# FFN weight input stored chunk by chunk and re-laid through DRAM scratch by DMAs on the Activation queue during the attention phase

A Trainium2 kernel in raw Bass, reviewed for correctness before it was run.

## The reference

~~~python
import numpy as np
import jax
import jax.numpy as jnp
def _softmax(x, axis=-1):
    return jax.nn.softmax(x, axis=axis)
def _gelu(x):
    return jax.nn.gelu(x, approximate=True)
def _silu(x):
    return jax.nn.silu(x)
def _sigmoid(x):
    return jax.nn.sigmoid(x)
def _layernorm(x, axis=-1, eps=1e-05):
    m = jnp.mean(x, axis=axis, keepdims=True)
    v = jnp.var(x, axis=axis, keepdims=True)
    return (x - m) / jnp.sqrt(v + eps)
def _scatter_add(tgt, idx, src, axis=0):
    return tgt.at[idx].add(src)
def _segment_sum(src, seg, n):
    return jax.ops.segment_sum(src, seg, n)
kernel_name = 'mk_seq_postln_d1_jaxref_r4_3ed2c7'
def setup_inputs(seed: int=0):
    np.random.seed(seed)
    _w = jnp.asarray
    def _L0_attn_setup():
        import jax, jax.numpy as jnp
        import numpy as np
        N_EMBD = 512
        N_HEADS = 16
        HEAD_DIM = N_EMBD // N_HEADS
        THETA = 10000.0
        def _rope_tables(seq_len, head_dim):
            inv = 1.0 / THETA ** (jnp.arange(0, head_dim, 2, dtype=jnp.float32) / head_dim)
            pos = jnp.arange(seq_len, dtype=jnp.float32)
            freqs = jnp.outer(pos, inv)
            return (jnp.cos(freqs)[None, :, None, :], jnp.sin(freqs)[None, :, None, :])
        def _apply_rope(t, cos, sin):
            B, S, H, D = t.shape
            tr = t.reshape(B, S, H, D // 2, 2)
            x0, x1 = (tr[..., 0], tr[..., 1])
            r0 = x0 * cos - x1 * sin
            r1 = x0 * sin + x1 * cos
            return jnp.stack([r0, r1], axis=-1).reshape(B, S, H, D)
        key = jax.random.key(seed)
        ks = jax.random.split(key, 9)
        B, S, E = (4, 512, N_EMBD)
        scale = 1.0 / np.sqrt(E)
        inp = {'x': jax.random.normal(ks[0], (B, S, E), dtype=jnp.float32), 'Wq': jax.random.normal(ks[1], (E, E), dtype=jnp.float32) * scale, 'bq': jnp.zeros((E,), dtype=jnp.float32), 'Wk': jax.random.normal(ks[2], (E, E), dtype=jnp.float32) * scale, 'bk': jnp.zeros((E,), dtype=jnp.float32), 'Wv': jax.random.normal(ks[3], (E, E), dtype=jnp.float32) * scale, 'bv': jnp.zeros((E,), dtype=jnp.float32), 'Wo': jax.random.normal(ks[4], (E, E), dtype=jnp.float32) * scale, 'bo': jnp.zeros((E,), dtype=jnp.float32)}
        return inp
    _L0_attn_in = _L0_attn_setup()
    def _L0_ffn_setup():
        import jax, jax.numpy as jnp
        import numpy as np
        HIDDEN = 512
        INTER = 1408
        B, S = (2, 512)
        def _ternary(key, shape):
            return jax.random.randint(key, shape, -1, 2).astype(jnp.float32)
        key = jax.random.key(seed)
        ks = jax.random.split(key, 7)
        x = jax.random.normal(ks[0], (B, S, HIDDEN), dtype=jnp.float32)
        gate_w = _ternary(ks[1], (INTER, HIDDEN))
        up_w = _ternary(ks[2], (INTER, HIDDEN))
        down_w = _ternary(ks[3], (HIDDEN, INTER))
        gate_s = jax.random.uniform(ks[4], (INTER,), minval=0.01, maxval=0.1, dtype=jnp.float32)
        up_s = jax.random.uniform(ks[5], (INTER,), minval=0.01, maxval=0.1, dtype=jnp.float32)
        down_s = jax.random.uniform(ks[6], (HIDDEN,), minval=0.01, maxval=0.1, dtype=jnp.float32)
        return {'x': x, 'gate_w': gate_w, 'up_w': up_w, 'down_w': down_w, 'gate_s': gate_s, 'up_s': up_s, 'down_s': down_s}
    _L0_ffn_in = _L0_ffn_setup()
    _d = {'L0_attn_x': _L0_attn_in['x'], 'L0_attn_Wq': _L0_attn_in['Wq'], 'L0_attn_bq': _L0_attn_in['bq'], 'L0_attn_Wk': _L0_attn_in['Wk'], 'L0_attn_bk': _L0_attn_in['bk'], 'L0_attn_Wv': _L0_attn_in['Wv'], 'L0_attn_bv': _L0_attn_in['bv'], 'L0_attn_Wo': _L0_attn_in['Wo'], 'L0_attn_bo': _L0_attn_in['bo'], 'L0_ffn_gate_w': _L0_ffn_in['gate_w'], 'L0_ffn_up_w': _L0_ffn_in['up_w'], 'L0_ffn_down_w': _L0_ffn_in['down_w'], 'L0_ffn_gate_s': _L0_ffn_in['gate_s'], 'L0_ffn_up_s': _L0_ffn_in['up_s'], 'L0_ffn_down_s': _L0_ffn_in['down_s']}
    _x0 = _d['L0_attn_x']
    _d['L0_attn_x'] = jax.random.normal(jax.random.fold_in(jax.random.key(seed), 1), (8, 1024, 512), dtype=_x0.dtype)
    del _x0
    return _d
def reference(L0_attn_x, L0_attn_Wq, L0_attn_bq, L0_attn_Wk, L0_attn_bk, L0_attn_Wv, L0_attn_bv, L0_attn_Wo, L0_attn_bo, L0_ffn_gate_w, L0_ffn_up_w, L0_ffn_down_w, L0_ffn_gate_s, L0_ffn_up_s, L0_ffn_down_s):
    def _L0_attn_ref(x, Wq, bq, Wk, bk, Wv, bv, Wo, bo):
        import jax, jax.numpy as jnp
        import numpy as np
        N_EMBD = 512
        N_HEADS = 16
        HEAD_DIM = N_EMBD // N_HEADS
        THETA = 10000.0
        def _rope_tables(seq_len, head_dim):
            inv = 1.0 / THETA ** (jnp.arange(0, head_dim, 2, dtype=jnp.float32) / head_dim)
            pos = jnp.arange(seq_len, dtype=jnp.float32)
            freqs = jnp.outer(pos, inv)
            return (jnp.cos(freqs)[None, :, None, :], jnp.sin(freqs)[None, :, None, :])
        def _apply_rope(t, cos, sin):
            B, S, H, D = t.shape
            tr = t.reshape(B, S, H, D // 2, 2)
            x0, x1 = (tr[..., 0], tr[..., 1])
            r0 = x0 * cos - x1 * sin
            r1 = x0 * sin + x1 * cos
            return jnp.stack([r0, r1], axis=-1).reshape(B, S, H, D)
        B, S, E = x.shape
        H, D = (N_HEADS, HEAD_DIM)
        q = (x @ Wq.T + bq).reshape(B, S, H, D)
        k = (x @ Wk.T + bk).reshape(B, S, H, D)
        v = (x @ Wv.T + bv).reshape(B, S, H, D)
        cos, sin = _rope_tables(S, D)
        q = _apply_rope(q, cos, sin)
        k = _apply_rope(k, cos, sin)
        qk = jnp.einsum('bshd,bstd->bsht', q, k) / jnp.sqrt(jnp.float32(D))
        att = jax.nn.softmax(qk, axis=-1)
        out = jnp.einsum('bsht,bstd->bshd', att, v)
        out = jnp.swapaxes(out, 1, 2).reshape(B, S, E)
        return out @ Wo.T + bo
    def _L0_ffn_ref(x, gate_w, up_w, down_w, gate_s, up_s, down_s):
        import jax, jax.numpy as jnp
        import numpy as np
        HIDDEN = 512
        INTER = 1408
        B, S = (2, 512)
        def _ternary(key, shape):
            return jax.random.randint(key, shape, -1, 2).astype(jnp.float32)
        b, s, h = x.shape
        xf = x.reshape(b * s, h)
        g = jnp.einsum('th,ih->ti', xf, gate_w) * gate_s
        u = jnp.einsum('th,ih->ti', xf, up_w) * up_s
        hdn = jax.nn.silu(g) * u
        out = jnp.einsum('ti,hi->th', hdn, down_w) * down_s
        return out.reshape(b, s, -1)
    x = L0_attn_x
    x = _layernorm(x + _L0_attn_ref(x, L0_attn_Wq, L0_attn_bq, L0_attn_Wk, L0_attn_bk, L0_attn_Wv, L0_attn_bv, L0_attn_Wo, L0_attn_bo), axis=-1)
    x = _layernorm(x + _L0_ffn_ref(x, L0_ffn_gate_w, L0_ffn_up_w, L0_ffn_down_w, L0_ffn_gate_s, L0_ffn_up_s, L0_ffn_down_s), axis=-1)
    return x
_drawn_inputs = setup_inputs
def setup_inputs(seed=0):
    import zlib
    import numpy as np
    out = dict(_drawn_inputs(seed))
    spreads = {'L0_attn_bq': (0.0, 0.1),
     'L0_attn_bk': (0.0, 0.1),
     'L0_attn_bv': (0.0, 0.1),
     'L0_attn_bo': (0.0, 0.1)}
    factors = {}
    for name, (base, spread) in spreads.items():
        noise = np.random.default_rng([zlib.crc32(name.encode()), seed]).standard_normal(out[name].shape)
        drawn = base * np.exp(spread * noise) if base else spread * noise
        out[name] = jnp.asarray(drawn.astype(out[name].dtype))
    for name, factor in factors.items():
        out[name] = (out[name] * factor).astype(out[name].dtype)
    return out
~~~

## The kernel before

This version passed the check below.

Parts that the change does not touch are left out, as marked.

~~~python
from contextlib import ExitStack
import concourse.bass as bass
from concourse import mybir
ALU = mybir.AluOpType
ACT = mybir.ActivationFunctionType
AX = mybir.AxisListType
F32 = mybir.dt.float32
F32R = mybir.dt.float32r
P = 128
E = 512
H = 16
D = E // H
KE = E // P
C = 4
B4 = 4
A8 = 8
I = B4 * A8
Q32 = 32
A4 = 4
W_ORDER = (1, 0, 2, 3)
INTER = 1408
NJ = INTER // P
KH = KE // 2
HALF = KH * P
OPS = 7
RAW = 4 * NJ * HALF + NJ * E
EPS = 1e-5
SCALE = float(D) ** -0.5
def at_least(eng, sem, count):
    if isinstance(count, int) and count <= 0:
        return
    eng.wait_ge(sem, count)
def steps(eng, step, peel, total, tail):
    for n in range(peel):
        step(n // 2, n % 2)
    with eng.Fori(peel // 2, total // 2) as i:
        for u in range(2):
            step(i, u)
    for n in range(total, total + tail):
        step(n // 2, n % 2)
def tile_of(i, u, lag, count):
    m, half, par = 2 * i + (u - lag), i + (u - lag) // 2, (u - lag) % 2
    if isinstance(m, int) and not 0 <= m < count:
        return None
    return m, half, par
def unit_steps(eng, step, peel, total, tail):
    for n in range(peel):
        step(n)
# ... lines 49 to 52 left out
def unit_of(s, lag, count):
    m = s - lag
    return None if isinstance(m, int) and not 0 <= m < count else m
def of_kind(w, made, raw):
    if w >= 2:
        return made, raw
    return (made.rearrange("p (h z k) -> p h z k", h=H, z=2),
            raw.rearrange("p (h k z) -> p h z k", h=H, z=2))
class Shared:
    def __init__(self, nc, ctx):
        def sb(name, shape, dt=F32):
            return ctx.enter_context(nc.sbuf_tensor(name, shape, dt))
        def sem(name):
            return ctx.enter_context(nc.semaphore(name))
        self.inexact = sb("inexact", [P, 1], mybir.dt.int32)
        self.wide = sb("wide", [P, 2, 4, E])
        self.slot0 = sb("slot0", [P, OPS, HALF], F32R)
        self.raw_loaded = sem("raw_loaded")
        self.slot_loaded = [sem(f"slot_loaded{i}") for i in range(3)]
        self.x1_stored, self.x1_cols_stored = sem("x1_stored"), sem("x1_cols_stored")
        self.f_hi_stored, self.f_lo_stored = sem("f_hi_stored"), sem("f_lo_stored")
def attention_phase(nc, shared, x_cols, x_rows, rope, w_qkvo, biases, ffn_w, eye, x1, x1_cols, gu_hi, gu_lo,
                    dn_hi, dn_lo, rope_halves, v_rows):
    UNITS = x_cols.shape[0] // 2
    LAGS = 5
    SLABS = UNITS
    PART = NJ * HALF // SLABS
    ROPES = rope.shape[0] // 2
    assert PART * SLABS == NJ * HALF and 6 * PART * SLABS == RAW
    x_cols2 = x_cols.rearrange("(m t) f k c -> m f t k c", t=2)
    x_rows2 = x_rows.rearrange("(m t) p e -> m p t e", t=2)
    x1_rows2 = x1.rearrange("(m t) p e -> m p t e", t=2)
    v_out2 = v_rows.rearrange("(m t) cb (a k) d -> m (cb a) t (k d)", t=2, a=A8)
    v_in2 = v_rows.rearrange("(m t) cb ak d -> m ak t cb d", t=2)
    x1_cols2 = x1_cols.rearrange("(m t) f e q c -> m t f e q c", t=2)
    with ExitStack() as ctx:
        def sb(name, shape, dt=F32):
            return ctx.enter_context(nc.sbuf_tensor(name, shape, dt))
        def sem(name):
            return ctx.enter_context(nc.semaphore(name))
        w_raw = shared.wide
        w_hi = sb("w_hi", [P, 4, KE, E], F32R)
        w_lo = sb("w_lo", [P, 4, KE, E], F32R)
        bias = sb("bias", [P, 4, E])
        ident = sb("ident", [P, P])
        own4 = sb("own4", [P, A4])
        xc = sb("xc", [P, 2, KE, P])
        xc_hi = sb("xc_hi", [P, 2, KE, P], F32R)
        xc_lo = sb("xc_lo", [P, 2, KE, P], F32R)
        rot = sb("rot", [P, 2, 2, D])
        qk_in = sb("qk_in", [P, 2, E])
# ... lines 104 to 125 left out
        x1_out = sb("x1_out", [P, 2, E])
        x1_turn = sb("x1_turn", [P, 2, KE, KE, Q32])
        f_all = sb("f_all", [P, 10, PART])
        f_hi = sb("f_hi", [P, 9, PART], F32R)
        f_lo = sb("f_lo", [P, 9, PART], F32R)
        f_abs = sb("f_abs", [P, 9, PART])
        lo_top = sb("lo_top", [P, SLABS])
        lo_top1 = sb("lo_top1", [P, 1])
        ones = sb("ones", [P, 1])
        ps_x = [ctx.enter_context(nc.psum_tensor(f"ps_x{b}", [P, E], F32)) for b in range(4)]
        ps_s = ctx.enter_context(nc.psum_tensor("ps_s", [P, 2, E], F32))
        ps_a = ctx.enter_context(nc.psum_tensor("ps_a", [P, 2, E], F32))
        bias_raw = prob[:, :, :].rearrange("p (w n) h -> p w (n h)", w=2)
        w_loaded = [[sem(f"w_loaded{w}_{k}") for k in range(KE)] for w in range(4)]
        w_hi_done, w_lo_done = sem("w_hi_done"), sem("w_lo_done")
        const_loaded, halves_made, halves_stored = sem("const_loaded"), sem("halves_made"), sem("halves_stored")
# ... lines 142 to 150 left out
        rotated = [sem(f"rotated_{w}") for w in "qk"]
        turned = [sem(f"turned_{w}") for w in "qk"]
        k_spread = sem("k_spread")
        v_stored, v8_loaded = sem("v_stored"), sem("v8_loaded")
        scores_done, max_done, sub_done, exp_done = sem("scores_done"), sem("max_done"), sem("sub_done"), sem("exp_done")
        sum_done, over_done, prob_done = sem("sum_done"), sem("over_done"), sem("prob_done")
        pT_done, spread_done = sem("pT_done"), sem("spread_done")
        av_done, ahi_done, alo_done, o_done = sem("av_done"), sem("ahi_done"), sem("alo_done"), sem("o_done")
        res_added, y_done, st_done, aggr_done = sem("res_added"), sem("y_done"), sem("st_done"), sem("aggr_done")
        eps_done, rstd_done, shift_done = sem("eps_done"), sem("rstd_done"), sem("shift_done")
        x1_done, x1_turned = sem("x1_done"), sem("x1_turned")
        x1_stored, x1_cols_stored = shared.x1_stored, shared.x1_cols_stored
        f_loaded, f_summed, f_hi_done, f_lo_done = (
            sem("f_loaded"), sem("f_summed"), sem("f_hi_done"), sem("f_lo_done"))
        f_hi_stored, f_lo_stored = shared.f_hi_stored, shared.f_lo_stored
        lo_seen, lo_reduced, lo_joined, flag_set = sem("lo_seen"), sem("lo_reduced"), sem("lo_joined"), sem("flag_set")
        block = ctx.enter_context(nc.Block())
        @block.sync
        def _(sp):
            for w in W_ORDER:
                at = W_ORDER.index(w)
                for k in range(KE):
                    if at >= 2:
                        sp.wait_ge(w_hi_done, KE * (at - 2) + k + 1)
                        sp.wait_ge(w_lo_done, KE * (at - 2) + k + 1)
                    sp.dma_start(w_raw[:, at % 2, k], w_qkvo[w, :, k]).then_inc(w_loaded[w][k], 16)
                    if at == 0 and k == 0:
                        sp.dma_start(xc[:, :], x_cols2[0]).then_inc(xc_loaded, 16)
                if at == 1:
                    for b in range(4):
                        sp.dma_start(bias_raw[:, b] if b < 2 else bias[:, b], biases[b:b + 1, :].to_broadcast([P, E]))\
                          .then_inc(const_loaded, 16)
                    sp.dma_start(ident[:, :], eye).then_inc(const_loaded, 16)
                    sp.dma_start(qT[:, 0].rearrange("p h i -> p (h i)").rearrange("p (g x) -> p g x", g=2 * ROPES),
                                 rope.rearrange("g p w d -> p g (w d)")).then_inc(const_loaded, 16)
            sp.wait_ge(halves_made, 2)
            sp.dma_start(rope_halves.rearrange("g p t w d -> p g t (w d)"),
                         qT[:, 1].rearrange("p h i -> p (h i)").rearrange("p (g t x) -> p g t x", g=ROPES, t=2))\
              .then_inc(halves_stored, 16)
            sp.wait_ge(halves_stored, 16)
            def first_of_next_phase():
                sp.wait_ge(x1_cols_stored, 16 * C * 4)
                sp.wait_ge(w_lo_done, 4 * KE)
                for t in range(8):
                    sp.dma_start(shared.wide[:, t // 4, t % 4], x1_cols[t].rearrange("f e q c -> (f e) (q c)"))\
                      .then_inc(shared.raw_loaded, 16)
                sp.wait_ge(f_hi_stored, 2 * 16 * (SLABS // 2))
                sp.dma_start(shared.slot0[:, :, :].bitcast(F32), gu_hi[:, :, 0:HALF].rearrange("o p c -> p o c"))\
                  .then_inc(shared.slot_loaded[0], 16)
            def step(s):
                if isinstance(s, int) and s == UNITS:
                    first_of_next_phase()
                if (m := unit_of(s, 0, UNITS)) is not None:
                    if not (isinstance(m, int) and m == 0):
                        at_least(sp, xhi_done, 2 * m)
                        at_least(sp, xlo_done, 2 * m)
                        sp.dma_start(xc[:, :], x_cols2[m]).then_inc(xc_loaded, 16)
                if (m := unit_of(s, 2, UNITS)) is not None:
                    at_least(sp, av_done, m)
                    sp.nop()
                    sp.wait_ge(v_stored, 16 * (m + 1))
                    sp.dma_start(v8[:, :], v_in2[m]).then_inc(v8_loaded, 16)
                if (m := unit_of(s, 2, UNITS)) is not None:
                    sp.wait_ge(f_lo_done, m + 1)
                    for dn, gu, half, stored in ((dn_hi, gu_hi, f_hi, f_hi_stored), (dn_lo, gu_lo, f_lo, f_lo_stored)):
                        sp.dma_start(dn[:, bass.ds(m * 2 * PART, 2 * PART)],
                                     half[:, 0:2].rearrange("p o c -> p (o c)").bitcast(F32)).then_inc(stored, 16)
                        sp.dma_start(gu[:, :, bass.ds(m * PART, PART)].rearrange("o p c -> p o c"),
                                     half[:, 2:9].bitcast(F32)).then_inc(stored, 16)
                if (m := unit_of(s, 1, UNITS)) is not None:
                    at_least(sp, f_lo_done, m)
                    sp.dma_start(f_all[:, 0:6].rearrange("p o c -> p (o c)"), ffn_w[m]).then_inc(f_loaded, 16)
                if (m := unit_of(s, 4, UNITS)) is not None:
                    sp.wait_ge(x1_done, 2 * m + 2)
                    sp.dma_start(x1_rows2[m], x1_out[:, :]).then_inc(x1_stored, 16)
                if (m := unit_of(s, 0, UNITS)) is not None:
                    for w in range(2):
                        at_least(sp, rotated[w], 2 * m)
                    sp.dma_start(rot[:, :], rope_halves[m % ROPES]).then_inc(rot_loaded, 16)
                if (m := unit_of(s, 4, UNITS)) is not None:
                    sp.wait_ge(x1_turned, 2 * m + 2)
                    for q in range(C):
                        sp.dma_start(x1_cols2[m, :, :, :, q].rearrange("t f e c -> e t f c"),
                                     x1_turn[32 * q:32 * q + 32].rearrange("e t f k r -> e t f (k r)"))\
                          .then_inc(x1_cols_stored, 16)
                if (m := unit_of(s, 2, UNITS)) is not None:
                    for t in range(2):
                        at_least(sp, y_done, 2 * (m - 1) + t + 1)
                        sp.dma_start(res[:, t], x_rows2[m, :, t]).then_inc(res_loaded[t], 16)
                if (m := unit_of(s, 1, UNITS)) is not None:
                    sp.wait_ge(biased[2], 2 * m + 2)
                    sp.dma_start(v_out2[m], v_in[:, :]).then_inc(v_stored, 16)
            unit_steps(sp, step, LAGS, UNITS, LAGS)
        @block.tensor
        def _(pe):
            def project(out, hi, lo, w, sem_done, first_use, next_av=None):
                for k in range(KE):
                    if first_use:
                        pe.wait_ge(w_hi_done, KE * W_ORDER.index(w) + k + 1)
                        pe.wait_ge(w_lo_done, KE * W_ORDER.index(w) + k + 1)
                    pe.matmul(out, hi[:, k], w_hi[:, w, k], start=(k == 0), stop=False)
                    pe.matmul(out, hi[:, k], w_lo[:, w, k], start=False, stop=False)
                    if k == KE - 1 and next_av is not None:
                        inputs_of_av(next_av)
                    last = pe.matmul(out, lo[:, k], w_hi[:, w, k], start=False, stop=(k == KE - 1))
                last.then_inc(sem_done, 1)
            def inputs_of_av(m):
# ... lines 258 to 261 left out
            def step(s):
                if (m := unit_of(s, 1, UNITS)) is not None:
                    first = isinstance(m, int) and m == 0
                    for t in range(2):
                        pe.wait_ge(xhi_done, 2 * m + t + 1)
                        pe.wait_ge(xlo_done, 2 * m + t + 1)
                        if t == 0:
                            at_least(pe, biased[2], 2 * m - 1)
                        else:
                            at_least(pe, y_done, 2 * (m - 3) + 1)
                        project(ps_x[2 * t][:, :], xc_hi[:, t], xc_lo[:, t], 1, proj_done[1], first and t == 0)
                        if t == 0:
                            at_least(pe, biased[2], 2 * m)
                        else:
                            at_least(pe, y_done, 2 * (m - 3) + 2)
                        project(ps_x[2 * t + 1][:, :], xc_hi[:, t], xc_lo[:, t], 0, proj_done[0], first and t == 0)
                    for t in range(2):
                        if t == 0:
                            pe.wait_ge(biased[1], 2 * m + 1)
                        else:
                            pe.wait_ge(biased[0], 2 * m + 1)
                        project(ps_x[t][:, :], xc_hi[:, t], xc_lo[:, t], 2, proj_done[2], first and t == 0)
                if (m := unit_of(s, 3, UNITS)) is not None:
                    pe.wait_ge(ahi_done, 2 * m + 2)
                    pe.wait_ge(alo_done, 2 * m + 2)
                    for t in range(2):
                        if (now := unit_of(s, 1, UNITS)) is not None:
                            pe.wait_ge(biased[1 - t], 2 * now + 2)
                        else:
                            at_least(pe, y_done, 2 * (m - 1) + t + 1)
                        project(ps_x[2 + t][:, :], aT_hi[:, t], aT_lo[:, t], 3, o_done,
                                isinstance(m, int) and m == 0 and t == 0,
                                next_av=s - 2 if t == 1 and not isinstance(s, int) else None)
                if (m := unit_of(s, 2, UNITS)) is not None:
                    if isinstance(m, int):
                        inputs_of_av(m)
                    for t in range(2):
# ... lines 299 to 308 left out
                if (m := unit_of(s, 1, UNITS)) is not None:
                    if isinstance(m, int) and m == 0:
                        pe.wait_ge(idle_cleared, 1)
                    at_least(pe, sub_done, m)
# ... lines 313 to 323 left out
                    last.then_inc(scores_done, 1)
                if isinstance(s, int) and s == UNITS + 2:
                    pe.wait_ge(lo_reduced, 1)
                    pe.matmul(ps_x[0][0:1, 0:1], lo_top1[:, :], ones[:, :], start=True, stop=True).then_inc(lo_joined, 1)
            unit_steps(pe, step, LAGS, UNITS, LAGS)
        @block.scalar
        def _(act):
            def split_x(m, t):
                act.wait_ge(xc_loaded, 16 * (m + 1))
                at_least(act, proj_done[2], 2 * (m - 1) + t + 1)
                act.activation(xc_hi[:, t], xc[:, t], ACT.Copy).then_inc(xhi_done, 1)
            for w in W_ORDER:
                for k in range(KE):
                    act.wait_ge(w_loaded[w][k], 16)
                    raw = w_raw[:, W_ORDER.index(w) % 2, k]
                    act.activation(*of_kind(w, w_hi[:, w, k], raw), ACT.Copy).then_inc(w_hi_done, 1)
                    if w == W_ORDER[0] and k == 0:
                        split_x(0, 0)
                        split_x(0, 1)
            def spread_k(m, t):
                if isinstance(m, int) and m == 0 and t == 0:
                    act.wait_ge(kX_zeroed, 1)
                act.wait_ge(turned[1], 2 * m + t + 1)
                at_least(act, scores_done, m)
                for c in range(C):
                    last = act.activation(kX[32 * c:32 * c + 32, t, :, c], kT[32 * c:32 * c + 32], ACT.Copy)
                last.then_inc(k_spread, 1)
            def step(s):
                if (m := unit_of(s, 2, UNITS)) is not None:
                    act.wait_ge(f_summed, 4 * m + 4)
                    at_least(act, f_hi_stored, 2 * 16 * m)
                    at_least(act, f_lo_done, m)
                    act.activation(f_hi[:, :, :], f_all[:, 1:10], ACT.Copy).then_inc(f_hi_done, 1)
                if (m := unit_of(s, 3, UNITS)) is not None:
                    act.wait_ge(av_done, m + 1)
# ... lines 359 to 365 left out
                if (m := unit_of(s, 3, UNITS)) is not None:
                    act.wait_ge(f_lo_done, m + 1)
                    act.activation(f_abs[:, :, :].rearrange("p o c -> p (o c)"),
                                   f_lo[:, :, :].rearrange("p o c -> p (o c)").bitcast(F32), ACT.Abs,
                                   accum_out=lo_top[:, bass.ds(m, 1)]).then_inc(lo_seen, 1)
                if (m := unit_of(s, 4, UNITS)) is not None:
                    act.wait_ge(shift_done, m + 1)
# ... lines 373 to 379 left out
                if (m := unit_of(s, 0, UNITS)) is not None:
                    if not (isinstance(m, int) and m == 0):
                        split_x(m, 0)
                        split_x(m, 1)
                if (m := unit_of(s, 2, UNITS)) is not None:
                    if isinstance(m, int) and m == 0:
                        act.wait_ge(own_made, 1)
                    act.wait_ge(pT_done, 2 * m + 2)
                    at_least(act, av_done, m)
                    for j in range(A4):
                        last = act.activation(pX[:, :, :, j].rearrange("p t n h -> p (t n) h"),
                                              pT[:, :, :, 0:H].rearrange("p t n h -> p (t n) h"),
                                              ACT.Copy, scale=own4[:, j:j + 1])
                    last.then_inc(spread_done, 1)
                if (m := unit_of(s, 1, UNITS)) is not None:
                    spread_k(m, 1)
            unit_steps(act, step, LAGS, UNITS, LAGS)
        @block.gpsimd
        def _(pool):
            def low_x(m, t):
                pool.wait_ge(xhi_done, 2 * m + t + 1)
                pool.tensor_tensor(xc_lo[:, t], xc[:, t], xc_hi[:, t].bitcast(F32), ALU.subtract).then_inc(xlo_done, 1)
            low_x(0, 0)
            low_x(0, 1)
            pool.memset(kX[:, :, :, :, :], 0.0).then_inc(kX_zeroed, 1)
            pool.memset(power[:, :], -0.5).then_inc(power_set, 1)
            pool.memset(eps[:, :], EPS).then_inc(power_set, 1)
            pool.memset(ones[:, :], 1.0).then_inc(power_set, 1)
            pool.wait_ge(power_set, 3)
            pool.wait_ge(const_loaded, 16 * 6)
            for w in range(2):
                pool.tensor_copy(*of_kind(w, bias[:, w], bias_raw[:, w])).then_inc(bias_made, 1)
# ... lines 412 to 425 left out
            def step(s):
# ... lines 427 to 433 left out
                if (m := unit_of(s, 2, UNITS)) is not None:
                    pool.wait_ge(f_hi_done, m + 1)
                    at_least(pool, f_lo_stored, 2 * 16 * m)
                    at_least(pool, lo_seen, m)
                    pool.tensor_tensor(f_lo[:, :, :], f_all[:, 1:10], f_hi[:, :, :].bitcast(F32), ALU.subtract)\
                        .then_inc(f_lo_done, 1)
                if (m := unit_of(s, 1, UNITS)) is not None:
                    rotate(m, 0, 1)
                if (m := unit_of(s, 3, UNITS)) is not None:
                    add_output_bias(m, 0)
                if (m := unit_of(s, 1, UNITS)) is not None:
                    rotate(m, 0, 0)
                    rotate(m, 1, 1)
                    rotate(m, 1, 0)
                if (m := unit_of(s, 3, UNITS)) is not None:
                    add_output_bias(m, 1)
                if (m := unit_of(s, 0, UNITS)) is not None:
                    if not (isinstance(m, int) and m == 0):
                        low_x(m, 0)
                        low_x(m, 1)
                if (m := unit_of(s, 1, UNITS)) is not None:
                    pool.wait_ge(f_loaded, 16 * (m + 1))
                    at_least(pool, f_hi_done, m)
                    at_least(pool, f_lo_done, m)
                    a21, a22, a12, a11 = (f_all[:, o] for o in (0, 3, 4, 5))
                    s1, s2, s3, s4 = (f_all[:, o] for o in (6, 7, 8, 9))
                    pool.tensor_tensor(s1, a21, a22, ALU.add).then_inc(f_summed, 1)
                    pool.tensor_tensor(s3, a11, a21, ALU.subtract).then_inc(f_summed, 1)
                    pool.wait_ge(f_summed, 4 * m + 1)
                    pool.tensor_tensor(s2, s1, a11, ALU.subtract).then_inc(f_summed, 1)
                    pool.wait_ge(f_summed, 4 * m + 3)
                    pool.tensor_tensor(s4, a12, s2, ALU.subtract).then_inc(f_summed, 1)
            unit_steps(pool, step, LAGS, UNITS, LAGS)
        @block.vector
        def _(dve):
            dve.memset(ps_s[:, :, :], 0.0).then_inc(idle_cleared, 1)
            for w in W_ORDER:
                at = W_ORDER.index(w)
                for k in range(KE):
                    dve.wait_ge(w_hi_done, KE * at + k + 1)
                    lo, raw = of_kind(w, w_lo[:, w, k], w_raw[:, at % 2, k])
                    hi, _raw = of_kind(w, w_hi[:, w, k], w_raw[:, at % 2, k])
                    dve.tensor_tensor(lo, raw, hi.bitcast(F32), ALU.subtract).then_inc(w_lo_done, 1)
                if at == 1:
                    dve.wait_ge(const_loaded, 16 * 6)
                    for z in range(2):
# ... lines 480 to 487 left out
            def add_bias(m, t, w):
                n = 2 * m + t
                dve.wait_ge(proj_done[w], n + 1)
                if w < 2:
                    at_least(dve, cos_done[w], n)
                    at_least(dve, sin_done[w], n)
                    bank, out = ps_x[2 * t + 1 - w], qk_in[:, w]
                else:
                    at_least(dve, v_stored, 16 * m)
                    bank, out = ps_x[t], v_in[:, t]
# ... lines 498 to 517 left out
            def step(s):
# ... lines 519 to 574 left out
                if (m := now4) is not None:
                    at_least(dve, x1_cols_stored, 16 * C * m)
                    for t in range(2):
                        dve.wait_ge(x1_done, 2 * m + t + 1)
                        dve.transpose(x1_turn[:, t].rearrange("p f k r -> p k f r"),
                                      x1_out[:, t].rearrange("p (k f e) -> p k f e", k=KE, f=KE))\
                           .then_inc(x1_turned, 1)
                if (m := now1) is not None:
# ... lines 583 to 596 left out
                if (m := now3) is not None:
                    for t in range(2):
                        dve.bn_aggr(mean_var[:, t], stats[:, t]).then_inc(aggr_done, 1)
                if isinstance(s, int) and s == UNITS + 2:
                    dve.wait_ge(lo_seen, SLABS)
                    dve.tensor_reduce(lo_top1[:, :], lo_top[:, :], AX.X, ALU.max).then_inc(lo_reduced, 1)
                    dve.wait_ge(lo_joined, 1)
                    dve.tensor_scalar(shared.inexact[0:1, :], ps_x[0][0:1, 0:1], 0.0, None, ALU.is_gt)\
                       .then_inc(flag_set, 1)
            unit_steps(dve, step, LAGS, UNITS, LAGS)
            dve.wait_ge(flag_set, 1)
def ffn_phase(nc, shared, x1, x1_cols, gu_hi, gu_lo, dn_hi, dn_lo, scales, down_s, out):
    inexact = shared.inexact
    T8, T4 = 8, 4
    SUPERS = x1.shape[0] // T8
    SLABS = x1.shape[0] // 2
# ... lines 613 to 615 left out
    with ExitStack() as ctx:
        def sb(name, shape, dt=F32):
            return ctx.enter_context(nc.sbuf_tensor(name, shape, dt))
        def bank(name):
            return ctx.enter_context(nc.psum_tensor(name, [P, E], F32))
        def sem(name):
            return ctx.enter_context(nc.semaphore(name))
# ... lines 623 to 667 left out
        ORDER = ((A11, bank_a), (S2, bank_b), (S3, bank_d), (S1, bank_e), (A12, bank_a), (A22, bank_d), (S4, bank_e))
        FIRST = 4
        def blocks(half, rows):
            return raw[:, rows].rearrange("p t (q k r) -> p k (t q) r", k=KE, r=Q32)[:, half * KH:half * KH + KH]
        def even(x):
# ... lines 673 to 675 left out
        OPERANDS = (B11, even(T2), even(T3), T1, B21, even(T4m), B22)
# ... lines 677 to 689 left out
        def _(sp):
            sp.dma_start(gu_scale[:, :, :], scales).then_inc(c_loaded, 16)
            sp.dma_start(dscale[:, :], down_s.to_broadcast([P, E])).then_inc(c_loaded, 16)
            sp.wait_ge(shared.f_hi_stored, 2 * 16 * SLABS)
            sp.wait_ge(shared.f_lo_stored, 2 * 16 * SLABS)
            sp.wait_ge(shared.x1_stored, 16 * SLABS)
            sp.wait_ge(shared.x1_cols_stored, 16 * C * SLABS)
            def load_slot(i, j):
                sp.dma_start(slots[i][:, :, :].bitcast(F32),
# ... lines 699 to 743 left out
            def load_low_down(n, j, before1, before2):
                at_least(sp, down1_done, before1)
                at_least(sp, down2_done, before2)
                sp.dma_start(wd_lo[:, :].bitcast(F32), dn_lo[:, E * j:E * j + E]).then_inc(dn_lo_loaded, 16)
            def general(n):
                for j in range(NJ):
# ... lines 750 to 764 left out
            def down_weights():
                for j in range(NJ):
                    sp.dma_start(wd[:, j].bitcast(F32), dn_hi[:, E * j:E * j + E]).then_inc(dn_loaded[j], 16)
            with sp.If(sp.value_load(inexact[0:1, 0:1], min_val=0, max_val=1)):
                down_weights()
# ... lines 770 to 776 left out
        def _(pe):
            def products(with_lo):
                def product(n, j, i):
# ... lines 780 to 807 left out
                    last.then_inc(prod_done, 1)
                def down(banks, hi, lo, j, r, first, last, low_count):
                    rows = slice(r * P, r * P + P)
                    pe.matmul(banks[r][:, :], hi[:, j % 2, rows], wd[:, j], start=first, stop=False,
# ... lines 812 to 817 left out
                def down1(n, j):
# ... lines 819 to 822 left out
                    if with_lo:
                        pe.wait_ge(dn_lo_loaded, 16 * (2 * NJ * n + (j + 1 if j < NJ - 1 else NJ + 1)))
                    for r in range(T4):
                        if j == 0:
# ... lines 827 to 829 left out
                def down2(n, j):
                    pe.wait_ge(h2hi_done, NJ * n + j + 1)
                    pe.wait_ge(h2lo_done, NJ * n + j + 1)
                    if with_lo:
                        pe.wait_ge(dn_lo_loaded, 16 * (2 * NJ * n + (NJ if j == 0 else NJ + j + 1)))
                    for r in range(T4):
                        if j == 0:
# ... lines 837 to 860 left out
        def _(act):
# ... lines 862 to 888 left out
            def step(n):
                now, next_ = super_of(n, 0), super_of(n, -1)
                if isinstance(n, int) and n == 0:
                    for i in range(OPS):
                        high_of_x(0, i)
                if now is None:
                    return
                for j in range(NJ):
                    if j == NJ - 1:
# ... lines 898 to 920 left out
        def _(pool):
# ... lines 922 to 926 left out
            def step(n):
# ... lines 928 to 935 left out
                if now is None:
                    return
                if next_ is not None:
                    sums(pool, next_)
# ... lines 940 to 945 left out
        def _(dve):
# ... lines 947 to 984 left out
            def read_sums(n, h):
                at_least(dve, out_stored[h], 16 * T4 * n)
                for r in range(T4):
                    if h == 0:
                        dve.wait_ge(down1_done, NJ * n + NJ)
                    else:
                        dve.wait_ge(rows2_done, T4 * n + r + 1)
                    dve.tensor_tensor(z[:, h, r], (acc, acc2)[h][r][:, :], dscale[:, :], ALU.mult).then_inc(z_read[h], 1)
# ... lines 993 to 1001 left out
            def moments(n, h):
                if isinstance(n, int):
                    dve.wait_ge(st_done[h], 8 * n + 4)
                for r in range(T4):
# ... lines 1006 to 1013 left out
            def step(n):
                now, last, next_ = super_of(n, 0), super_of(n, 1), super_of(n, -1)
                if isinstance(n, int) and n == 0:
                    sums(dve, 0)
                    for i in range(OPS):
# ... lines 1019 to 1035 left out
                if now is None:
                    return
                if next_ is not None:
                    low_of_x(next_, 0)
                read_sums(n, 0)
                add_rows(n)
                if next_ is not None:
                    for i in range(1, OPS):
                        low_of_x(next_, i)
                read_sums(n, 1)
            run(dve, step)
def post_ln_layer(nc, x_cols, x_rows, rope, w_qkvo, biases, ffn_w, scales, down_s, eye, head_mask, out):
    tiles = x_cols.shape[0]
    x1 = nc.dram_tensor("x1_rows", [tiles, P, E], F32, kind="Internal").ap()
    x1_cols = nc.dram_tensor("x1_cols", [tiles, KE, Q32, C, KE * Q32], F32, kind="Internal").ap()
    gu_hi, gu_lo = (nc.dram_tensor(f"gu_{n}", [OPS, P, NJ * HALF], F32, kind="Internal").ap() for n in ("hi", "lo"))
    dn_hi, dn_lo = (nc.dram_tensor(f"dn_{n}", [P, NJ * E], F32, kind="Internal").ap() for n in ("hi", "lo"))
    rope_halves = nc.dram_tensor("rope_halves", [rope.shape[0] // 2, P, 2, 2, D], F32, kind="Internal").ap()
    v_rows = nc.dram_tensor("v_rows", [tiles, C * B4, P, D], F32, kind="Internal").ap()
    with ExitStack() as ctx:
        shared = Shared(nc, ctx)
        attention_phase(nc, shared, x_cols, x_rows, rope, w_qkvo, biases, ffn_w, eye, x1, x1_cols, gu_hi, gu_lo,
                        dn_hi, dn_lo, rope_halves, v_rows)
        ffn_phase(nc, shared, x1, x1_cols, gu_hi, gu_lo, dn_hi, dn_lo, scales, down_s, out)
def kernel(**inputs):
    import numpy as np
    import concourse.bacc as bacc
    from concourse import mybir as mb
    from concourse.bass_utils import run_bass_kernel_spmd
    x = np.asarray(inputs["L0_attn_x"])
    NB, S, _ = x.shape
    TB = S // P
    con = np.ascontiguousarray
    by_tile = x.reshape(NB, TB, A8, B4, C, E).transpose(0, 1, 4, 3, 2, 5).reshape(NB * TB, P, E)
    by_row = x.reshape(NB, H, TB, A8, E).transpose(0, 2, 1, 3, 4).reshape(NB * TB, P, E)
    T = lambda name: np.asarray(inputs[name]).T
    square = lambda w: w.reshape(KE, P, E).transpose(1, 0, 2)
    gate = T("L0_ffn_gate_w").reshape(KE, P, NJ, P).transpose(1, 2, 0, 3).reshape(P, NJ, KE * P)
    up = T("L0_ffn_up_w").reshape(KE, P, NJ, P).transpose(1, 2, 0, 3).reshape(P, NJ, KE * P)
    down = T("L0_ffn_down_w").reshape(NJ, P, E).transpose(1, 0, 2)
    slabs = NB * TB // 2
    half = lambda w, z: w[:, :, z * HALF:(z + 1) * HALF].reshape(P, slabs, NJ * HALF // slabs)
    ffn = np.concatenate([half(up, 0), down.reshape(P, slabs, NJ * E // slabs), half(up, 1), half(gate, 1),
                          half(gate, 0)], axis=2).transpose(1, 0, 2)
    inv = (1.0 / np.float32(10000.0) ** (np.arange(0, D, 2, dtype=np.float32) / np.float32(D))).astype(np.float32)
    angle = np.outer(np.arange(S, dtype=np.float32), inv).astype(np.float32)
    cos, sin = np.cos(angle).astype(np.float32), np.sin(angle).astype(np.float32)
    table = np.stack([np.stack([cos, cos], -1), np.stack([-sin, sin], -1)], 1).reshape(S, 2, D)
    table = table.reshape(TB, A8, B4, C, 2, D).transpose(0, 3, 2, 1, 4, 5).reshape(TB, P, 2, D)
    per_chunk = lambda name: np.asarray(inputs[name]).reshape(NJ, P).T
    arrays = {
        "x_cols": con(by_tile.reshape(NB * TB, P, KE, P).transpose(0, 3, 2, 1)),
        "x_rows": con(by_row),
        "rope": con(table),
        "w_qkvo": con(np.stack([square(T("L0_attn_W" + w)) for w in "qkvo"])),
        "biases": con(np.stack([np.asarray(inputs["L0_attn_b" + w]) for w in "qkvo"])),
        "ffn_w": con(ffn),
        "scales": con(np.stack([per_chunk("L0_ffn_gate_s"), per_chunk("L0_ffn_up_s")], 1)),
        "down_s": con(np.asarray(inputs["L0_ffn_down_s"]).reshape(1, E)),
        "eye": np.eye(P, dtype=np.float32),
        "head_mask": con(np.tile(np.eye(A8, dtype=np.float32), (H, 1))),
    }
    nc = bacc.Bacc("TRN2", target_bir_lowering=False, num_devices=1)
    args = [nc.dram_tensor(name, a.shape, mb.dt.from_np(a.dtype), kind="ExternalInput").ap()
            for name, a in arrays.items()]
    out = nc.dram_tensor("out", (NB * TB, P, E), mb.dt.float32, kind="ExternalOutput").ap()
    post_ln_layer(nc, *args, out)
    got = run_bass_kernel_spmd(nc, [arrays], core_ids=[0]).results[0]["out"]
    return con(got.reshape(NB, TB, H, A8, E).transpose(0, 2, 1, 3, 4).reshape(NB, S, E))
~~~

## The change

The host now packs gate, up and down side by side per inner chunk instead of pre-cutting them for `f_all[:, 0:6]`. At the head of its first five steps the Activation engine issues DRAM-to-DRAM copies that sort the packed chunks into `gu_raw` and `dn_raw`. The sync engine then fills `f_all` from that scratch with three loads per unit. It waits only for the chunks relayed so far, so the re-layout overlaps the start of attention.

~~~diff
--- before.py
+++ after.py
@@ -19,12 +19,13 @@
 A4 = 4
 W_ORDER = (1, 0, 2, 3)
 INTER = 1408
 NJ = INTER // P
+CHUNK = 2 * KE * P + E
+FFN = NJ * CHUNK
 KH = KE // 2
 HALF = KH * P
 OPS = 7
-RAW = 4 * NJ * HALF + NJ * E
 EPS = 1e-5
 SCALE = float(D) ** -0.5
 def at_least(eng, sem, count):
     if isinstance(count, int) and count <= 0:
@@ -71,15 +72,16 @@
         self.slot_loaded = [sem(f"slot_loaded{i}") for i in range(3)]
         self.x1_stored, self.x1_cols_stored = sem("x1_stored"), sem("x1_cols_stored")
         self.f_hi_stored, self.f_lo_stored = sem("f_hi_stored"), sem("f_lo_stored")
 def attention_phase(nc, shared, x_cols, x_rows, rope, w_qkvo, biases, ffn_w, eye, x1, x1_cols, gu_hi, gu_lo,
-                    dn_hi, dn_lo, rope_halves, v_rows):
+                    dn_hi, dn_lo, gu_raw, dn_raw, rope_halves, v_rows):
     UNITS = x_cols.shape[0] // 2
     LAGS = 5
     SLABS = UNITS
+    SLAB = FFN // SLABS
     PART = NJ * HALF // SLABS
     ROPES = rope.shape[0] // 2
-    assert PART * SLABS == NJ * HALF and 6 * PART * SLABS == RAW
+    assert SLAB * SLABS == FFN and PART * SLABS == NJ * HALF
     x_cols2 = x_cols.rearrange("(m t) f k c -> m f t k c", t=2)
     x_rows2 = x_rows.rearrange("(m t) p e -> m p t e", t=2)
     x1_rows2 = x1.rearrange("(m t) p e -> m p t e", t=2)
     v_out2 = v_rows.rearrange("(m t) cb (a k) d -> m (cb a) t (k d)", t=2, a=A8)
@@ -162,9 +164,22 @@
         x1_stored, x1_cols_stored = shared.x1_stored, shared.x1_cols_stored
         f_loaded, f_summed, f_hi_done, f_lo_done = (
             sem("f_loaded"), sem("f_summed"), sem("f_hi_done"), sem("f_lo_done"))
         f_hi_stored, f_lo_stored = shared.f_hi_stored, shared.f_lo_stored
+        relaid = sem("relaid")
         lo_seen, lo_reduced, lo_joined, flag_set = sem("lo_seen"), sem("lo_reduced"), sem("lo_joined"), sem("flag_set")
+        RELAY = ((0, 1), (2, 3), (4, 5), (6, 7), (8, 9, 10))
+        def chunk_parts(j):
+            parts = []
+            for dst, at, n in ((3, 0, HALF), (2, HALF, HALF), (0, 2 * HALF, HALF), (1, 3 * HALF, HALF),
+                               (None, 4 * HALF, E)):
+                src, lo = j * CHUNK + at, j * n
+                while n:
+                    w = min(n, SLAB - src % SLAB)
+                    parts.append((dst, src, lo, lo + w))
+                    src, lo, n = src + w, lo + w, n - w
+            return parts
+        relay_parts = [sum(len(chunk_parts(j)) for js in RELAY[:s + 1] for j in js) for s in range(LAGS)]
         block = ctx.enter_context(nc.Block())
         @block.sync
         def _(sp):
             for w in W_ORDER:
@@ -218,9 +233,14 @@
                         sp.dma_start(gu[:, :, bass.ds(m * PART, PART)].rearrange("o p c -> p o c"),
                                      half[:, 2:9].bitcast(F32)).then_inc(stored, 16)
                 if (m := unit_of(s, 1, UNITS)) is not None:
                     at_least(sp, f_lo_done, m)
-                    sp.dma_start(f_all[:, 0:6].rearrange("p o c -> p (o c)"), ffn_w[m]).then_inc(f_loaded, 16)
+                    sp.wait_ge(relaid, 16 * (relay_parts[s - 1] if isinstance(s, int) and s < LAGS else relay_parts[-1]))
+                    sp.dma_start(f_all[:, 1:3].rearrange("p o c -> p (o c)"), dn_raw[:, bass.ds(m * 2 * PART, 2 * PART)])\
+                      .then_inc(f_loaded, 16)
+                    sp.dma_start(f_all[:, 0], gu_raw[0, :, bass.ds(m * PART, PART)]).then_inc(f_loaded, 16)
+                    sp.dma_start(f_all[:, 3:6], gu_raw[1:4, :, bass.ds(m * PART, PART)].rearrange("o p c -> p o c"))\
+                      .then_inc(f_loaded, 16)
                 if (m := unit_of(s, 4, UNITS)) is not None:
                     sp.wait_ge(x1_done, 2 * m + 2)
                     sp.dma_start(x1_rows2[m], x1_out[:, :]).then_inc(x1_stored, 16)
                 if (m := unit_of(s, 0, UNITS)) is not None:
@@ -339,8 +359,12 @@
                     act.activation(*of_kind(w, w_hi[:, w, k], raw), ACT.Copy).then_inc(w_hi_done, 1)
                     if w == W_ORDER[0] and k == 0:
                         split_x(0, 0)
                         split_x(0, 1)
+            def relay(j):
+                for dst, src, lo, hi in chunk_parts(j):
+                    act.dma_start(dn_raw[:, lo:hi] if dst is None else gu_raw[dst, :, lo:hi],
+                                  ffn_w[src // SLAB, :, src % SLAB:src % SLAB + hi - lo]).then_inc(relaid, 16)
             def spread_k(m, t):
                 if isinstance(m, int) and m == 0 and t == 0:
                     act.wait_ge(kX_zeroed, 1)
                 act.wait_ge(turned[1], 2 * m + t + 1)
@@ -392,9 +416,14 @@
                                               ACT.Copy, scale=own4[:, j:j + 1])
                     last.then_inc(spread_done, 1)
                 if (m := unit_of(s, 1, UNITS)) is not None:
                     spread_k(m, 1)
-            unit_steps(act, step, LAGS, UNITS, LAGS)
+            def step_with_relay(s):
+                if isinstance(s, int) and s < LAGS:
+                    for j in RELAY[s]:
+                        relay(j)
+                step(s)
+            unit_steps(act, step_with_relay, LAGS, UNITS, LAGS)
         @block.gpsimd
         def _(pool):
             def low_x(m, t):
                 pool.wait_ge(xhi_done, 2 * m + t + 1)
@@ -451,9 +480,9 @@
                     if not (isinstance(m, int) and m == 0):
                         low_x(m, 0)
                         low_x(m, 1)
                 if (m := unit_of(s, 1, UNITS)) is not None:
-                    pool.wait_ge(f_loaded, 16 * (m + 1))
+                    pool.wait_ge(f_loaded, 3 * 16 * (m + 1))
                     at_least(pool, f_hi_done, m)
                     at_least(pool, f_lo_done, m)
                     a21, a22, a12, a11 = (f_all[:, o] for o in (0, 3, 4, 5))
                     s1, s2, s3, s4 = (f_all[:, o] for o in (6, 7, 8, 9))
@@ -1049,14 +1078,16 @@
     x1 = nc.dram_tensor("x1_rows", [tiles, P, E], F32, kind="Internal").ap()
     x1_cols = nc.dram_tensor("x1_cols", [tiles, KE, Q32, C, KE * Q32], F32, kind="Internal").ap()
     gu_hi, gu_lo = (nc.dram_tensor(f"gu_{n}", [OPS, P, NJ * HALF], F32, kind="Internal").ap() for n in ("hi", "lo"))
     dn_hi, dn_lo = (nc.dram_tensor(f"dn_{n}", [P, NJ * E], F32, kind="Internal").ap() for n in ("hi", "lo"))
+    gu_raw = nc.dram_tensor("gu_raw", [4, P, NJ * HALF], F32, kind="Internal").ap()
+    dn_raw = nc.dram_tensor("dn_raw", [P, NJ * E], F32, kind="Internal").ap()
     rope_halves = nc.dram_tensor("rope_halves", [rope.shape[0] // 2, P, 2, 2, D], F32, kind="Internal").ap()
     v_rows = nc.dram_tensor("v_rows", [tiles, C * B4, P, D], F32, kind="Internal").ap()
     with ExitStack() as ctx:
         shared = Shared(nc, ctx)
         attention_phase(nc, shared, x_cols, x_rows, rope, w_qkvo, biases, ffn_w, eye, x1, x1_cols, gu_hi, gu_lo,
-                        dn_hi, dn_lo, rope_halves, v_rows)
+                        dn_hi, dn_lo, gu_raw, dn_raw, rope_halves, v_rows)
         ffn_phase(nc, shared, x1, x1_cols, gu_hi, gu_lo, dn_hi, dn_lo, scales, down_s, out)
 def kernel(**inputs):
     import numpy as np
     import concourse.bacc as bacc
@@ -1073,11 +1104,9 @@
     gate = T("L0_ffn_gate_w").reshape(KE, P, NJ, P).transpose(1, 2, 0, 3).reshape(P, NJ, KE * P)
     up = T("L0_ffn_up_w").reshape(KE, P, NJ, P).transpose(1, 2, 0, 3).reshape(P, NJ, KE * P)
     down = T("L0_ffn_down_w").reshape(NJ, P, E).transpose(1, 0, 2)
     slabs = NB * TB // 2
-    half = lambda w, z: w[:, :, z * HALF:(z + 1) * HALF].reshape(P, slabs, NJ * HALF // slabs)
-    ffn = np.concatenate([half(up, 0), down.reshape(P, slabs, NJ * E // slabs), half(up, 1), half(gate, 1),
-                          half(gate, 0)], axis=2).transpose(1, 0, 2)
+    ffn = np.concatenate([gate, up, down], axis=2).reshape(P, slabs, FFN // slabs).transpose(1, 0, 2)
     inv = (1.0 / np.float32(10000.0) ** (np.arange(0, D, 2, dtype=np.float32) / np.float32(D))).astype(np.float32)
     angle = np.outer(np.arange(S, dtype=np.float32), inv).astype(np.float32)
     cos, sin = np.cos(angle).astype(np.float32), np.sin(angle).astype(np.float32)
     table = np.stack([np.stack([cos, cos], -1), np.stack([-sin, sin], -1)], 1).reshape(S, 2, D)
~~~

## The check

The check is the build for the chip, then a run in the instruction-level simulator with its race detector on. The run must end, and the outputs must be finite and agree with the reference within bounds. The ways it can end:

A. it passes
B. a data race: two accesses to the same memory (SBUF, PSUM or DRAM) that nothing orders, a PSUM bank conflict among them
C. a semaphore race: a wait that different increments can meet, or an increment or clear that is not ordered with a wait and can change what the wait sees
D. deadlock or hang: instructions wait on each other for ever, whether the build finds the cycle, the simulator stops, or the run times out
E. NaN or inf turns up in an output or on the way
F. wrong values: finite, but they differ from the reference by more than the check allows
G. a read of memory that was never written or still holds another tile's data, or an access out of bounds
H. the build refuses the kernel: no space, an operand or instruction that the hardware rules do not allow, or a check of the builder such as low-precision accumulation
I. the chip stops the program with an error

## The review, before the run

**Sizes.** `FFN` = 11·1536 = 16896. With 32 units, `SLAB` is 528 and `PART` is 88, so the assert holds.

**Layout.** Each chunk is gate0, gate1, up0, up1, down, sent to destinations 3, 2, 0, 1 and `dn_raw`. The loads put up0 in `f_all[:, 0]`, down in 1:3, and up1, gate1, gate0 in 3:6. That matches `a21, a22, a12, a11 = (f_all[:, o] for o in (0, 3, 4, 5))`. `lo = j * n` is taken before `n` shrinks. Pieces are cut at multiples of 528, so no source slice leaves its slab. Safe.

**Coverage.** Unit m reads gate/up columns up to 88(m+1) and down columns up to 176(m+1). `RELAY[0]` alone gives 512 and 1024 columns. Units 0 to 3 need at most 352 and 704, and later units wait for everything. No read reaches unwritten scratch if the waits mean what they say.

**`f_all` and `f_loaded`.** Three loads of 16 per unit meet `pool.wait_ge(f_loaded, 3 * 16 * (m + 1))`. The next unit's loads wait for `at_least(sp, f_lo_done, m)`, which follows the sums and the split. Only one unit's loads are in flight, so this count is exact. Safe.

**Progress.** SP at step s needs `RELAY[s-1]`, which Activation issues at the head of its step s-1. Activation step 0 has no work, and step 1 needs nothing from SP beyond loads issued earlier. No cycle found.

**Resources.** There is one more semaphore and no more SBUF. The 85 copies bring `relaid` to 1360, below the 2048 that `x1_cols_stored` already reaches. Every access pattern takes its partitions from dim 0.

**`relaid`, the place that deserves the least trust.** All copies share one semaphore: `.then_inc(relaid, 16)`. SP waits for a prefix of them: `16 * (relay_parts[s - 1] if isinstance(s, int) and s < LAGS else relay_parts[-1])`.

Chunk 0 gives 7 pieces and chunk 1 gives 8, so the wait at s = 1 is for 240. For that to mean "chunks 0 and 1 have landed", no other increment may be possible before all fifteen copies have landed.

`step_with_relay` issues `RELAY[0]`, then an Activation step 0 that does and waits for nothing, then `RELAY[1]`. Nothing holds `RELAY[1]` until SP has passed 240. Any of its increments can stand in for a missing one from the first fifteen.

At s = 2 the overlap is certain. Earlier in that step SP passes `sp.wait_ge(f_lo_done, m + 1)` for unit 0. That needs `f_hi_done` from Activation's step 2, which comes after `RELAY[2]` was issued. SP then waits for `relay_parts[1]` with `RELAY[2]` possibly in flight. Steps 3 and 4 repeat the pattern. Only the full-count wait from s = 5 is sound.

One issuing queue does not rescue it. The Trainium skill's "DMA: Bandwidth & Descriptors" says completion is not FIFO per issuing engine. It also says that with two in-flight DMAs on one semaphore, the later one's early increments can fill the earlier one's count.

The older code avoids this. It has one semaphore per weight load (`w_loaded[w][k]`), one per residual half (`res_loaded[t]`), and one per down chunk (`dn_loaded[j]`). `const_loaded` is waited at its full 16·6. The partial wait on `f_hi_stored` is exact because each unit's stores finish before the next unit's `f_hi` is written.

The race detector should therefore object at the `relaid` wait. A data race on `gu_raw` or `dn_raw` is the consequence and could be the name reported instead. If the detector treats one queue's completions as ordered, the version passes, since its values are right.

**DRAM overlap.** Later relays write disjoint columns. The older code already reads `gu_hi[:, :, 0:HALF]` while other columns are being stored, so strided DRAM ranges should not alias in the detector.

**Numerics.** The weights are copied bit for bit, and the arithmetic is unchanged.

A 0.10, B 0.08, C 0.76, D 0.02, E 0.005, F 0.01, G 0.01, H 0.01, I 0.005

Forecast: C.

## The result

The version failed with a semaphore race.

~~~text
SemaphoreRace: SP (I-99) waits for semaphore $183 relaid >= 240, which can be met by Activation (I-1971) (incremented it to 16), Activation (I-1972) (incremented it to 32), Activation (I-1973) (incremented it to 48), Activation (I-1974) (incremented it to 64), Activation (I-1975) (incremented it to 80), Activation (I-1976) (incremented it to 96), Activation (I-1977) (incremented it to 112), Activation (I-1978) (incremented it to 128), Activation (I-1979) (incremented it to 144), Activation (I-1980) (incremented it to 160), Activation (I-1981) (incremented it to 176), Activation (I-1982) (incremented it to 192), Activation (I-1983) (incremented it to 208), Activation (I-1984) (incremented it to 224), Activation (I-1985) (incremented it to 240) and also by Activation (I-1976) (incremented it to 96), Activation (I-1977) (incremented it to 112), Activation (I-1978) (incremented it to 128), Activation (I-1979) (incremented it to 144), Activation (I-1980) (incremented it to 160), Activation (I-1981) (incremented it to 176), Activation (I-1982) (incremented it to 192), Activation (I-1983) (incremented it to 208), Activation (I-1984) (incremented it to 224), Activation (I-1985) (incremented it to 240), Activation (I-1986) (incremented it to 256), Activation (I-1987) (incremented it to 27 [cut]
~~~

## The repair

A later version passed the same check. Against the failing version:

~~~diff
--- before.py
+++ after.py
@@ -159,32 +159,32 @@
         pT_done, spread_done = sem("pT_done"), sem("spread_done")
         av_done, ahi_done, alo_done, o_done = sem("av_done"), sem("ahi_done"), sem("alo_done"), sem("o_done")
         res_added, y_done, st_done, aggr_done = sem("res_added"), sem("y_done"), sem("st_done"), sem("aggr_done")
         eps_done, rstd_done, shift_done = sem("eps_done"), sem("rstd_done"), sem("shift_done")
         x1_done, x1_turned = sem("x1_done"), sem("x1_turned")
         x1_stored, x1_cols_stored = shared.x1_stored, shared.x1_cols_stored
         f_loaded, f_summed, f_hi_done, f_lo_done = (
             sem("f_loaded"), sem("f_summed"), sem("f_hi_done"), sem("f_lo_done"))
         f_hi_stored, f_lo_stored = shared.f_hi_stored, shared.f_lo_stored
-        relaid = sem("relaid")
+        relaid = [sem(f"relaid{b}") for b in range(LAGS)]
         lo_seen, lo_reduced, lo_joined, flag_set = sem("lo_seen"), sem("lo_reduced"), sem("lo_joined"), sem("flag_set")
         RELAY = ((0, 1), (2, 3), (4, 5), (6, 7), (8, 9, 10))
         def chunk_parts(j):
             parts = []
             for dst, at, n in ((3, 0, HALF), (2, HALF, HALF), (0, 2 * HALF, HALF), (1, 3 * HALF, HALF),
                                (None, 4 * HALF, E)):
                 src, lo = j * CHUNK + at, j * n
                 while n:
                     w = min(n, SLAB - src % SLAB)
                     parts.append((dst, src, lo, lo + w))
                     src, lo, n = src + w, lo + w, n - w
             return parts
-        relay_parts = [sum(len(chunk_parts(j)) for js in RELAY[:s + 1] for j in js) for s in range(LAGS)]
+        relay_parts = [sum(len(chunk_parts(j)) for j in RELAY[s]) for s in range(LAGS)]
         block = ctx.enter_context(nc.Block())
         @block.sync
         def _(sp):
             for w in W_ORDER:
                 at = W_ORDER.index(w)
                 for k in range(KE):
                     if at >= 2:
                         sp.wait_ge(w_hi_done, KE * (at - 2) + k + 1)
                         sp.wait_ge(w_lo_done, KE * (at - 2) + k + 1)
@@ -228,19 +228,20 @@
                 if (m := unit_of(s, 2, UNITS)) is not None:
                     sp.wait_ge(f_lo_done, m + 1)
                     for dn, gu, half, stored in ((dn_hi, gu_hi, f_hi, f_hi_stored), (dn_lo, gu_lo, f_lo, f_lo_stored)):
                         sp.dma_start(dn[:, bass.ds(m * 2 * PART, 2 * PART)],
                                      half[:, 0:2].rearrange("p o c -> p (o c)").bitcast(F32)).then_inc(stored, 16)
                         sp.dma_start(gu[:, :, bass.ds(m * PART, PART)].rearrange("o p c -> p o c"),
                                      half[:, 2:9].bitcast(F32)).then_inc(stored, 16)
                 if (m := unit_of(s, 1, UNITS)) is not None:
                     at_least(sp, f_lo_done, m)
-                    sp.wait_ge(relaid, 16 * (relay_parts[s - 1] if isinstance(s, int) and s < LAGS else relay_parts[-1]))
+                    batch = s - 1 if isinstance(s, int) and s < LAGS else LAGS - 1
+                    sp.wait_ge(relaid[batch], 16 * relay_parts[batch])
                     sp.dma_start(f_all[:, 1:3].rearrange("p o c -> p (o c)"), dn_raw[:, bass.ds(m * 2 * PART, 2 * PART)])\
                       .then_inc(f_loaded, 16)
                     sp.dma_start(f_all[:, 0], gu_raw[0, :, bass.ds(m * PART, PART)]).then_inc(f_loaded, 16)
                     sp.dma_start(f_all[:, 3:6], gu_raw[1:4, :, bass.ds(m * PART, PART)].rearrange("o p c -> p o c"))\
                       .then_inc(f_loaded, 16)
                 if (m := unit_of(s, 4, UNITS)) is not None:
                     sp.wait_ge(x1_done, 2 * m + 2)
                     sp.dma_start(x1_rows2[m], x1_out[:, :]).then_inc(x1_stored, 16)
                 if (m := unit_of(s, 0, UNITS)) is not None:
@@ -354,22 +355,22 @@
                 act.activation(xc_hi[:, t], xc[:, t], ACT.Copy).then_inc(xhi_done, 1)
             for w in W_ORDER:
                 for k in range(KE):
                     act.wait_ge(w_loaded[w][k], 16)
                     raw = w_raw[:, W_ORDER.index(w) % 2, k]
                     act.activation(*of_kind(w, w_hi[:, w, k], raw), ACT.Copy).then_inc(w_hi_done, 1)
                     if w == W_ORDER[0] and k == 0:
                         split_x(0, 0)
                         split_x(0, 1)
-            def relay(j):
+            def relay(s, j):
                 for dst, src, lo, hi in chunk_parts(j):
                     act.dma_start(dn_raw[:, lo:hi] if dst is None else gu_raw[dst, :, lo:hi],
-                                  ffn_w[src // SLAB, :, src % SLAB:src % SLAB + hi - lo]).then_inc(relaid, 16)
+                                  ffn_w[src // SLAB, :, src % SLAB:src % SLAB + hi - lo]).then_inc(relaid[s], 16)
             def spread_k(m, t):
                 if isinstance(m, int) and m == 0 and t == 0:
                     act.wait_ge(kX_zeroed, 1)
                 act.wait_ge(turned[1], 2 * m + t + 1)
                 at_least(act, scores_done, m)
                 for c in range(C):
                     last = act.activation(kX[32 * c:32 * c + 32, t, :, c], kT[32 * c:32 * c + 32], ACT.Copy)
                 last.then_inc(k_spread, 1)
             def step(s):
@@ -414,19 +415,19 @@
                         last = act.activation(pX[:, :, :, j].rearrange("p t n h -> p (t n) h"),
                                               pT[:, :, :, 0:H].rearrange("p t n h -> p (t n) h"),
                                               ACT.Copy, scale=own4[:, j:j + 1])
                     last.then_inc(spread_done, 1)
                 if (m := unit_of(s, 1, UNITS)) is not None:
                     spread_k(m, 1)
             def step_with_relay(s):
                 if isinstance(s, int) and s < LAGS:
                     for j in RELAY[s]:
-                        relay(j)
+                        relay(s, j)
                 step(s)
             unit_steps(act, step_with_relay, LAGS, UNITS, LAGS)
         @block.gpsimd
         def _(pool):
             def low_x(m, t):
                 pool.wait_ge(xhi_done, 2 * m + t + 1)
                 pool.tensor_tensor(xc_lo[:, t], xc[:, t], xc_hi[:, t].bitcast(F32), ALU.subtract).then_inc(xlo_done, 1)
             low_x(0, 0)
             low_x(0, 1)
~~~

## Which parts matter

Each of these was run through the same check:

- only the part of the repair at lines 181 to 181 (from `relay_parts = [sum(len(chunk_parts(j)) for js in RELAY[:s + 1] for j i`) of the failing version: failed with a semaphore race, as before
- the repair without its part at lines 181 to 181 (from `relay_parts = [sum(len(chunk_parts(j)) for js in RELAY[:s + 1] for j i`) of the failing version: deadlocked ("DeadlockException: Deadlock detected! / simulate(): machine quiescent with 29 timeline(s) still parked — deadlock: /   core 0 I-120: parked on SemWait { wait: SyncWait { sync_type: semaphore, id: 184, ant_name: Some("relaid1"), wait_mode: sem_ge_imm, wait_value: Some(496), wait_reg: None }, receive_overhead_ns: 0 }")

## Why

The fault is one semaphore, `relaid`, that every re-layout copy increments with `.then_inc(relaid, 16)`. In steps 1 to 4 SP waits on it for only a prefix of those copies: `16 * (relay_parts[s - 1] if isinstance(s, int) and s < LAGS else relay_parts[-1])`.

**Counts.** A piece ends at each multiple of `SLAB` = 528.
- Chunk 0 covers columns 0 to 1536 and gives 7 pieces. Chunk 1 covers 1536 to 3072 and gives 8. `RELAY[0]` is therefore 15 copies, and SP's first wait is 16·15 = 240, the value in the message.
- Chunks 2 and 3 give 8 pieces each, so the cumulative count after `RELAY[1]` is 31 and the wait at s = 2 is 496.

**Order of events.** Activation issues `RELAY[0]` at the head of step 0. The only lag-0 work shown there is skipped for unit 0. It then issues `RELAY[1]` at the head of step 1. Nothing between the two batches waits for SP to pass 240.

In the message the first set is I-1971 to I-1985, which is 15 increments ending at 240, the whole of `RELAY[0]`. The next number, I-1986, is then the first copy of `RELAY[1]`. The second set starts at I-1976 and includes I-1986. So the wait could be met with I-1971 to I-1975 missing and later copies filling the count. A value of 240 does not mean that chunks 0 and 1 have landed.

By the same reasoning the waits at s = 2, 3 and 4 are also partial. The message as printed concerns the first wait, so nothing is shown for those. From s = 5 the wait is for all 85 copies, 1360, which only the full set can reach.

**Repair.** `relaid = [sem(f"relaid{b}") for b in range(LAGS)]`, `relay(s, j)` with `.then_inc(relaid[s], 16)`, and the wait on `relaid[batch]` give each batch its own semaphore. Each wait then needs every increment that its semaphore ever receives, so no later copy can stand in. SP takes batches 0 to 3 in steps 1 to 4 and batch 4 from then on. Every batch has been waited for before the loop relies on it, so this cures the fault and does not merely quiet the check.

The `relay_parts` line has to change with the split, but does not remove the race by itself. The runs of parts show both halves:
- With only that line, all copies still share `relaid` and the same kind of race is reported.
- With everything except that line, no race is reported and the run deadlocks. In code order, Activation issues the 16 copies of `RELAY[1]` at the head of its step 1, raising `relaid1` to 256 at most. SP at s = 2 then waits for the old cumulative value: `wait_value: Some(496)` on `relaid1`. No later instruction increments that semaphore, so SP stays parked. This is not a cycle but a count that can never be reached.

**Nothing to do with it.** The host packing, the piece cutting, the order of operands in `f_all`, and `pool.wait_ge(f_loaded, 3 * 16 * (m + 1))` are unchanged in the version that passed.

**Not settled.** The message is cut and does not say why exactly the first five increments drop out of the second set. No run shows wrong values or a data race on `gu_raw` or `dn_raw`.

## On a chip

It could do harm: the Trainium skill's page "DMA: Bandwidth & Descriptors" says that DMAs in flight on one semaphore can fill each other's counts and reports stale data seen on trn2. Each copy here has an outermost dimension of 128 rows on both sides and so would run on 16 engines, so engines that are ahead in `RELAY[1]` could lift `relaid` to 240 while another still owes writes of `RELAY[0]`, and SP could load old bytes of `gu_raw` or `dn_raw` where the owed columns are among those it loads. No chip run is shown, and how often this would happen is not known.

## The review in hindsight

The review was right in letter, semaphore and first failing wait. The deciding step was to turn the batches into numbers (7 + 8 pieces, a wait for 240) and then ask what keeps the next batch from incrementing: "Nothing holds `RELAY[1]` until SP has passed 240." The tool's second set of increments, which includes I-1986, is that statement in instruction numbers.

It also refused the tempting defence that one issuing queue finishes in order, and it separated the exact waits (`f_loaded`, `const_loaded`, the last `relaid` wait) from the partial ones. Its judgement that the layout, coverage and progress were safe is borne out by the repaired version, which keeps all three and passes. No real flaw stands out in it.

## What to carry to other kernels

When several DMAs increment one semaphore and a wait asks for only some of them, check what stops the next DMA from being issued before that wait passes. If nothing does, and nothing makes the counted DMAs finish before it is issued either, the count does not say which copies have landed, even when all come from one queue. Give each batch its own semaphore and wait for its full count. Change the counts from cumulative to per-batch in the same edit, because on the semaphore of any batch after the first a cumulative count is more than that batch ever adds, so the wait is never met and the kernel deadlocks.
